# A change to a kernel

A Trainium2 kernel in raw Bass. Each change is traced through the code before it is run; then its result is given, and at the end why.

## The inputs

From the reference program:

~~~python
kernel_name = 'mk_xattn_ffn_d1_seqx_r2_c2380f'
_drawn_inputs = setup_inputs
def setup_inputs(seed: int=0):
    np.random.seed(seed)
    _w = jnp.asarray
    def _rec_inputs():
        import jax
        import jax.numpy as jnp
        _rk = jax.random.key(seed)
        x = -0.0003929 + 0.9999 * jax.random.normal(jax.random.fold_in(_rk, 1), (8, 512, 2048), jnp.float32)
        _lenS = 512 - jax.random.randint(jax.random.fold_in(_rk, 7), (8,), 0, max(1, 512 // 4) + 1, jnp.int32)
        _lenS2 = 512 - jax.random.randint(jax.random.fold_in(_rk, 8), (8,), 0, max(1, 512 // 4) + 1, jnp.int32)
        _ctx_4096P = jax.random.normal(jax.random.fold_in(_rk, 11), (8, 16, 2048), jnp.float32)
        _ctx_4096c = jax.random.dirichlet(jax.random.fold_in(_rk, 511), 0.3 * jnp.ones((16,), jnp.float32), (8, 512))
        _ctx_4096t = jnp.einsum('bsk,bkd->bsd', _ctx_4096c, _ctx_4096P)
        _ctx_4096t = _ctx_4096t * jax.lax.rsqrt(jnp.mean(jnp.square(_ctx_4096t)) + 1e-12) * 0.953939
        ctx_4096 = 2.81802e-05 + 1.00001 * (_ctx_4096t + 0.3 * jax.random.normal(jax.random.fold_in(_rk, 611), (8, 512, 2048), jnp.float32))
        return (x, ctx_4096)
    x, ctx_4096 = _rec_inputs()
    def _L0_xattn_setup():
        import jax, jax.numpy as jnp
        import numpy as np
        EMB_DIM = 256
        HEADS = 8
        key = jax.random.key(seed)
        kq, kk, kv = jax.random.split(key, 3)
        B, C, N = (8, EMB_DIM, 2048)
        q = jax.random.normal(kq, (B, C, N), dtype=jnp.float32)
        k = jax.random.normal(kk, (B, C, N), dtype=jnp.float32)
        v = jax.random.normal(kv, (B, C, N), dtype=jnp.float32)
        return {'q': q, 'k': k, 'v': v}
    _L0_xattn_all = _L0_xattn_setup()
    _L0_xattn_in = {k: v for k, v in _L0_xattn_all.items() if k in ()}
    del _L0_xattn_all
    def _L0_ffn_setup():
        import jax, jax.numpy as jnp
        import numpy as np
        LORA_SCALE = 16.0 / jnp.sqrt(16.0)
        TOP_K = 2
        key = jax.random.key(seed)
        k1, k2, k3, k4 = jax.random.split(key, 4)
        B_, S, D, O, E, R = (4, 1024, 2048, 2048, 4, 16)
        x = jax.random.normal(k1, (B_, S, D), dtype=jnp.float32)
        router_w = jax.random.normal(k2, (E, D), dtype=jnp.float32) * 0.02
        A = jax.random.normal(k3, (E, R, D), dtype=jnp.float32) * 0.02
        B = jax.random.normal(k4, (O,), dtype=jnp.float32)
        B = jax.random.normal(k4, (E, O, R), dtype=jnp.float32) * 0.02
        return {'x': x, 'router_w': router_w, 'A': A, 'B': B}
    _L0_ffn_all = _L0_ffn_setup()
    _L0_ffn_in = {k: v for k, v in _L0_ffn_all.items() if k in ('router_w', 'A', 'B')}
    del _L0_ffn_all
    return {'x': x, 'ctx_4096': ctx_4096, 'L0_ffn_router_w': _L0_ffn_in['router_w'], 'L0_ffn_A': _L0_ffn_in['A'], 'L0_ffn_B': _L0_ffn_in['B']}
def setup_inputs(seed=0):
    import zlib
    import numpy as np
    out = dict(_drawn_inputs(seed))
    spreads = {}
    factors = {}
    for name, (base, spread) in spreads.items():
        noise = np.random.default_rng([zlib.crc32(name.encode()), seed]).standard_normal(out[name].shape)
        drawn = base * np.exp(spread * noise) if base else spread * noise
        out[name] = jnp.asarray(drawn.astype(out[name].dtype))
    for name, factor in factors.items():
        out[name] = (out[name] * factor).astype(out[name].dtype)
    return out
~~~

## The kernel

This version passes the check below. Parts that the changes do not touch are left out, as marked.

~~~python
from contextlib import ExitStack
import concourse.bass as bass
from concourse import mybir
P = 128
ALU = mybir.AluOpType
ACT = mybir.ActivationFunctionType
AX = mybir.AxisListType
F32 = mybir.dt.float32
F32R = mybir.dt.float32r
BF16 = mybir.dt.bfloat16
EPS = 1e-5
LORA_SCALE = 4.0
G = 4
CH = 4
NCH = G * CH
DH = 64
E = 4
R = 16
ER = E * R
NQ = ER + E + 1
COL_SUM = ER + E
COL_SQ = 72
COL_BEATS = 74
COL_RANK = COL_BEATS + 2 * E * E
COL_GREC = COL_RANK + E
COL_GSCALE = COL_GREC + 2
COL_MID = COL_GSCALE + 2
VW = P + 2
C_IDENT = 0
C_ONES = P
C_ORDER = 2 * P
C_HALF = 2 * P + 2 * E * E
C_WIDTH = C_HALF + 2
def after(eng, sem, value):
    if value > 0:
        eng.wait_ge(sem, value)
def xattn_lora_moe_kernel(nc, x, xt, ctxt, wt, bt, consts, out):
    N = x.shape[-1]
    NT = x.shape[0] * x.shape[1] // P
    NP = NT // 2
    W = N // G
    H2 = N // 2
    assert W == CH * P and N == NCH * P and P == 2 * DH and NT % 2 == 0
    x_rows = x.rearrange("b c n -> (b c) n")
    FIRST = -8
    LAST = 4 * (NT - 1) + 29
    with ExitStack() as stack:
        def sb(name, shape, dt=F32):
            return stack.enter_context(nc.sbuf_tensor(name, shape, dt))
        def bank(name, shape=(P, 512)):
            return stack.enter_context(nc.psum_tensor(name, list(shape), F32))
        def sem(name):
            return stack.enter_context(nc.semaphore(name))
        ctx_sb = sb("ctx_sb", [P, 4, NCH // 2, VW, 2])
        ek_sb = sb("ek_sb", [P, 2, NCH, P])
        x_sb = sb("x_sb", [P, 4, N])
        y_sb = sb("y_sb", [P, 8, NCH, P])
# ... lines 58 to 62 left out
        max_n = sb("max_n", [P, 2, P])
# ... lines 64 to 94 left out
        b_hi = sb("b_hi", [P, N], F32R)
        b_lo = sb("b_lo", [P, N], F32R)
# ... lines 97 to 100 left out
        b_rows = sq_a[:].rearrange("p h n -> p (h n)")
        kv_ps = [bank("kv_ps0"), bank("kv_ps1")]
        raw_ps = [bank("raw_ps0", (P, 2, 256)), bank("raw_ps1", (P, 2, 256))]
        num_ps = bank("num_ps", (P, 2, 512))
        delta_ps = [bank("delta_ps0"), bank("delta_ps1")]
        max_ps = num_ps[:, 0, 3 * P:4 * P]
        ctx_landed = [sem(f"ctx_landed{i}") for i in range(4)]
        x_landed = [sem(f"x_landed{i}") for i in range(4)]
        y_landed = [sem(f"y_landed{i}") for i in range(8)]
        out_stored = [sem(f"out_stored{i}") for i in range(8)]
        last_stored = sem("last_stored")
# ... lines 112 to 115 left out
        kmaxT_done = sem("kmaxT_done")
        kv_done = sem("kv_done")
        num_done = sem("num_done")
        raw_done = sem("raw_done")
# ... lines 120 to 123 left out
        delta_done = sem("delta_done")
# ... lines 125 to 136 left out
        b_hi_made = sem("b_hi_made")
        max_made = sem("max_made")
        kmax_made = sem("kmax_made")
# ... lines 140 to 146 left out
        attn_made = sem("attn_made")
        out_made = sem("out_made")
        b_lo_made = sem("b_lo_made")
# ... lines 150 to 173 left out
        def tile_at(q, offset):
            t, g = divmod(q - offset, 4)
            return (t, g) if 0 <= t < NT else (None, g)
        def pair_at(q, offset):
            p, r = divmod(q - 4 - offset, 8)
            return p if r == 0 and 0 <= p < NP else None
        def delta_at(q):
            p, i = divmod(q - 21, 8)
            return (p, i) if 0 <= p < NP else (None, i)
        def chunks(g):
            return slice(g * CH, (g + 1) * CH)
        def cols(g):
            return slice(g * W, (g + 1) * W)
        def pair_slots(p):
            return slice(2 * (p % 4), 2 * (p % 4) + 2)
        block = stack.enter_context(nc.Block())
        @block.sync
        def _(sp):
            PIECES = 2
            CP = NCH // 2 // PIECES
            XW = N // PIECES
            YC = NCH // PIECES
# ... lines 196 to 205 left out
            def store(t, k):
                c = slice(k * YC, (k + 1) * YC)
                sp.dma_start(out[t, :, c, :].rearrange("p j c -> p (j c)"),
                             y_sb[:, t % 8, c, :].rearrange("p j c -> p (j c)")).then_inc(out_stored[t % 8], 16)
            def store_last(i):
                c = slice(2 * i, 2 * i + 2)
                sp.dma_start(out[NT - 2:NT, :, c, :].rearrange("t p j c -> p t (j c)"),
                             y_sb[:, pair_slots(NP - 1), c, :].rearrange("p t j c -> p t (j c)")
                             ).then_inc(last_stored, 16)
# ... lines 215 to 217 left out
            def quarters_done(q, offset):
                return min(q - offset + 1, 4 * NT)
# ... lines 220 to 231 left out
            STEP = 4 // PIECES
            for q in range(0, 4 * NT + 28, STEP):
                last = q + STEP - 1
                p, r = divmod(q - 26, 8)
                if 0 <= p < NP - 1:
                    t, k = 2 * p + r // STEP % 2, r // (2 * STEP)
                    after(sp, raw_done, quarters_done(q - 1, 7))
                    sp.wait_ge(out_made, 8 * p + 8 // PIECES * (k + 1))
                    store(t, k)
                t, r = divmod(q + 10, 4)
                if 3 <= t < NT:
                    after(sp, num_done, 4 * (t - 4) + r + STEP)
                    load_x(t, r // STEP)
                t, r = divmod(q, 4)
                if 2 <= t < NT:
                    after(sp, raw_done, quarters_done(q, 7))
                    if t >= 8:
                        sp.wait_ge(out_stored[t % 8], 16 * PIECES * (t // 8))
                    load_y(t, r // STEP)
                t, r = divmod(q + 16, 4)
                if t < NT:
                    sp.wait_ge(kv_done, 4 * (t - 4) + r + STEP)
                    load_ctx(t, r // STEP)
            for i in range(8):
                sp.wait_ge(out_made, 8 * (NP - 1) + i + 1)
                store_last(i)
            for k in range(8):
                uses = len(range(k, NT - 2, 8))
                sp.wait_ge(out_stored[k], 16 * PIECES * uses)
            sp.wait_ge(last_stored, 16 * 8)
        @block.gpsimd
        def _(pool):
            def shift(t, g):
                if t is None:
                    return
                if g == 0:
                    pool.wait_ge(row_made, t + 1)
                after(pool, kv_done, 4 * (t - 2) + g + 1)
                pool.tensor_tensor(ek_sb[:, t % 2, chunks(g), :].rearrange("p (a b) c -> p a b c", b=2),
                                   ctx_sb[:, t % 4, 2 * g:2 * g + 2, 1:P + 1, :].rearrange("p a c b -> p a b c"),
                                   kmax_row[:, t % 2, :].unsqueeze(1).unsqueeze(1).to_broadcast([P, 2, 2, P]),
                                   ALU.subtract).then_inc(shifted, 1)
            def add_x(t, g):
                if t is None:
                    return
                if g == 0:
                    pool.wait_ge(y_landed[t % 8], 32 * (t // 8 + 1))
                pool.wait_ge(attn_made, 4 * t + g + 1)
                y = y_sb[:, t % 8, chunks(g), :].rearrange("p j c -> p (j c)")
                pool.tensor_tensor(y, attnT[:, g, :], y, ALU.add).then_inc(x1_made, 1)
            def root1(q):
                t, g = tile_at(q, 0)
                if t is None or g:
                    return
                i = t % 4
                pool.wait_ge(var1e_made, t + 1)
                pool.tensor_tensor(rstd1[:, i:i + 1], var1e[:, i:i + 1], minus_half, ALU.pow).then_inc(rstd1_made, 1)
            def root2(q):
                p = pair_at(q, 13)
                if p is None:
                    return
                pool.wait_ge(negmean2_made, p + 1)
                pool.tensor_tensor(mean_sq[:], negmean2[:], negmean2[:], ALU.mult).then_inc(mean_sq_made, 1)
                pool.wait_ge(ex2_made, p + 1)
                pool.wait_ge(mean_sq_made, p + 1)
                pool.tensor_tensor(var2e[:], ex2[:], mean_sq[:], ALU.subtract).then_inc(var2e_made, 1)
                pool.wait_ge(var2e_made, p + 1)
                pool.tensor_tensor(rstd2[:], var2e[:], minus_half.to_broadcast([P, 2]),
                                   ALU.pow).then_inc(rstd2_made, 1)
# ... lines 301 to 304 left out
                pool.memset(kv_sb[h * DH:(h + 1) * DH, :, den:den + 1], 1.0).then_inc(kv_ones_made, 1)
                pool.wait_ge(kv_ones_made, h + 1)
            pool.wait_ge(cst_landed, 16)
            for q in range(FIRST, LAST + 1):
                root1(q)
                shift(*tile_at(q, -3))
                root2(q)
                add_x(*tile_at(q, 5))
        @block.tensor
        def _(pe):
            def turn_max(q):
                t, g = tile_at(q, -4)
                if t is None or g:
                    return
                pe.wait_ge(max_made, 4 * t + 4)
                after(pe, attn_made, 4 * (t - 3) + 3)
                pe.transpose(max_ps, max_n[:, t % 2, :], ident).then_inc(maxT_done, 1)
            def spread_kmax(q):
                t, g = tile_at(q, -3)
                if t is None or g:
                    return
                pe.wait_ge(kmax_made, t + 1)
                after(pe, kv_copied, 2 * t - 2)
                pe.transpose(kv_ps[t % 2][:, P:2 * P], kmax[:, t % 2:t % 2 + 1].to_broadcast([P, P]),
                             ident).then_inc(kmaxT_done, 1)
# ... lines 330 to 345 left out
            def numerator(t, g):
                if t is None:
                    return
                if g == 0:
                    pe.wait_ge(kv_copied, 2 * t + 2)
                    pe.wait_ge(kmax_made, min(t + 3, NT))
                if g % 2 == 0:
                    pe.wait_ge(q_made, 2 * t + g // 2 + 1)
                after(pe, attn_made, 4 * t + g)
                for j in range(CH):
                    c = g * CH + j
                    at = j % 2 * 2 * (DH + 1)
                    mm = pe.matmul(num_ps[:, j // 2, at:at + 2 * (DH + 1)], x_sb[:, t % 4, c * P:(c + 1) * P],
                                   kv_sb[:, t % 2, :], start=True, stop=True, skip_group_check=True)
                mm.then_inc(num_done, 1)
            def project(t, g):
                if t is None:
                    return
                p, odd = divmod(t, 2)
                if g == 0:
                    after(pe, lo_made, p - 1)
                    if t == 0:
                        pe.wait_ge(w_centred, 1)
                pe.wait_ge(x1_made, 4 * t + g + 1)
                for j in range(g * CH, (g + 1) * CH):
                    for half in range(2):
                        c = slice(half * DH, (half + 1) * DH)
                        mm = pe.matmul(raw_ps[p % 2][c, odd, 0:NQ], y_sb[:, t % 8, j, c], w_sb[:, j, :],
                                       start=(odd == 0 and j == 0), stop=(j == NCH - 1), skip_group_check=True)
                mm.then_inc(raw_done, 1)
            def fold_squares(q):
                t, g = tile_at(q, 10)
                if t is None or g:
                    return
                pe.wait_ge(sq_made, 2 * t + 2)
                after(pe, kv_copied, 2 * min(t + 2, NT))
                after(pe, row_made, min(t + 4, NT))
                for k in range(NCH // 4):
                    for s in range(4):
                        sq = sq_b if k >= 2 else sq_a[:, t % 2, :]
                        at = (4 * k + s) % 8 * P
                        mm = pe.matmul(kv_ps[(t + 1) % 2][32 * s:32 * s + 32, 2 * P:3 * P], ones[:, 0:32],
                                       sq[:, at:at + P], start=(k == 0), stop=(k == 3), skip_group_check=True)
                mm.then_inc(sq_folded, 1)
            def sum_squares(q):
                t, g = tile_at(q, 12)
                if t is None or g:
                    return
                p, odd = divmod(t, 2)
                pe.wait_ge(sq_summed, t + 1)
                pe.matmul(raw_ps[p % 2][:, odd, COL_SQ:COL_SQ + 2], sq_sum[:, t % 2, :], ones[:, 0:2],
                          start=False, stop=True, skip_group_check=True).then_inc(sq_done, 1)
            def turn_mid(q):
                p = pair_at(q, 15)
                if p is None:
                    return
                pe.wait_ge(mid_made, 2 * p + 2)
                for d in range(2):
                    pe.transpose(raw_ps[p % 2][:, d, COL_MID:COL_MID + P], mid[:, d, :], ident).then_inc(midT_done, 1)
            def delta(p, i):
                if p is None:
                    return
                if i == 0:
                    pe.wait_ge(lo_made, p + 1)
                    if p == 0:
                        pe.wait_ge(b_hi_made, 1)
                        pe.wait_ge(b_lo_made, 4)
                after(pe, out_made, 8 * p + i - 1)
                for k in range(2):
                    j = 2 * i + k
                    to = delta_ps[i % 2][:, k * 2 * P:(k + 1) * 2 * P]
                    pe.matmul(to, b_hi[:, j * P:(j + 1) * P], midT[:, p % 2, :], start=True, stop=False)
                    mm = pe.matmul(to, b_lo[:, j * P:(j + 1) * P], midT[:, p % 2, :], start=False, stop=True)
                mm.then_inc(delta_done, 1)
# ... lines 420 to 424 left out
            pe.wait_ge(cst_landed, 16)
            for _ in range(40):
                pe.transpose(raw_ps[0][:, 0, 0:P], ident, ident)
            for q in range(FIRST, LAST + 1):
                delta(*delta_at(q))
                turn_max(q)
                sum_squares(q)
                if q == 1:
                    sum_w()
                numerator(*tile_at(q, 5))
                spread_kmax(q)
                kv(*tile_at(q, 0))
                project(*tile_at(q, 7))
                fold_squares(q)
                turn_mid(q)
        @block.scalar
        def _(act):
            def spread_row(t):
                if not 0 <= t < NT:
                    return
                act.wait_ge(kmaxT_done, t + 1)
                after(act, shifted, 4 * (t - 1))
                act.activation(kmax_row[:, t % 2, :], kv_ps[t % 2][:, P:2 * P], ACT.Copy).then_inc(row_made, 1)
# ... lines 448 to 460 left out
            def keys(t, h):
                if not 0 <= t < NT:
                    return
                act.wait_ge(shifted, 4 * t + 2 * h + 2)
                k = ek_sb[:, t % 2, 8 * h:8 * h + 8, :].rearrange("p j c -> p (j c)")
                act.activation(k, k, ACT.Exp).then_inc(ek_made, 1)
            def queries(t, h):
                if not 0 <= t < NT:
                    return
                act.wait_ge(nbias1_made, t + 1)
                half = x_sb[:, t % 4, h * H2:(h + 1) * H2]
                act.activation(half, half, ACT.Exp, bias=nbias1[:, t % 4:t % 4 + 1],
                               scale=rstd1[:, t % 4:t % 4 + 1]).then_inc(q_made, 1)
            def square_x1(t, h):
                if not 0 <= t < NT:
                    return
                act.wait_ge(x1_made, 4 * t + 2 * h + 2)
                after(act, sq_folded, t if h else t - 1)
                if t == 0 and h == 0:
                    act.wait_ge(b_lo_made, 4)
                to = sq_b[:] if h else sq_a[:, t % 2, :]
                act.activation(to, y_sb[:, t % 8, 8 * h:8 * h + 8, :].rearrange("p j c -> p (j c)"),
                               ACT.Square).then_inc(sq_made, 1)
            def copy_kv(t):
                if not 0 <= t < NT:
                    return
                act.wait_ge(rz_made, 2 * t + 2)
                after(act, num_done, 4 * (t - 1))
                if t == 0:
                    act.wait_ge(kv_ones_made, 2)
                for h in range(2):
                    d = slice(h * DH, (h + 1) * DH)
                    act.activation(kv_sb[d, t % 2, h * (DH + 1):h * (DH + 1) + DH], kv_ps[t % 2][d, 1:DH + 1], ACT.Copy,
                                   scale=rz[d, t % 2:t % 2 + 1]).then_inc(kv_copied, 1)
            def copy_squares(t):
                if not 0 <= t < NT:
                    return
                act.wait_ge(sq_folded, t + 1)
                after(act, sq_done, t - 1)
                act.activation(sq_sum[:, t % 2, :], kv_ps[(t + 1) % 2][:, 2 * P:3 * P], ACT.Copy,
                               scale=1.0 / 32.0).then_inc(sq_summed, 1)
            def gate_exp(q):
                p = pair_at(q, 14)
                if p is None:
                    return
                act.wait_ge(rstd2_made, p + 1)
                act.wait_ge(below_made, p + 1)
                for d in range(2):
                    act.activation(gexp[:, d, :], below_max[:, d, :], ACT.Exp,
                                   scale=rstd2[:, d:d + 1]).then_inc(gexp_made, 1)
            def mid_high(q):
                p = pair_at(q, 16)
                if p is None:
                    return
                act.wait_ge(midT_done, 2 * p + 2)
                after(act, delta_done, 8 * (p - 1))
                act.activation(midT[:, p % 2, :].rearrange("p (d c) -> p d c", d=2),
                               raw_ps[p % 2][:, :, COL_MID:COL_MID + P], ACT.Copy).then_inc(hi_made, 1)
            act.wait_ge(cst_landed, 16)
            act.activation(junk[:, 0:P], ident, ACT.Exp).then_inc(tables_loaded, 1)
            act.wait_ge(tables_loaded, 1)
            for q in range(FIRST, LAST + 1):
                T, r = divmod(q, 4)
                if r == 0:
                    mid_high(q)
                    square_x1(T - 2, 0)
                    copy_kv(T - 1)
                    sum_x(T + 1)
                if r == 1:
                    keys(T, 1)
                    spread_row(T + 1)
                    square_x1(T - 2, 1)
                    queries(T - 1, 1)
                if r == 2:
                    gate_exp(q)
                    square_x(T + 1)
                if r == 3:
                    copy_squares(T - 2)
                    keys(T + 1, 0)
                    queries(T, 0)
                if q == 2:
                    act.wait_ge(w_summed, 1)
                    act.activation(w_mean[:], raw_ps[1][:, 0, 0:ER + E], ACT.Copy,
                                   scale=1.0 / N).then_inc(w_mean_made, 1)
                if q == 0:
                    act.wait_ge(b_landed, 16)
                    act.activation(b_hi[:], b_rows, ACT.Copy).then_inc(b_hi_made, 1)
        @block.vector
        def _(dve):
            def max_part(t, g):
                if t is None:
                    return
                if g == 0:
                    dve.wait_ge(ctx_landed[t % 4], 32 * (t // 4 + 1))
                    after(dve, maxT_done, t - 1)
                c = slice(g * 32, (g + 1) * 32)
                dve.tensor_reduce(max_n[:, t % 2, c], ctx_sb[:, t % 4, :, 1 + g * 32:33 + g * 32, :].rearrange("p a c b -> p c a b"), AX.XY,
                                  ALU.max).then_inc(max_made, 1)
            def max_whole(q):
                t, g = tile_at(q, -4)
                if t is None or g:
                    return
                dve.wait_ge(maxT_done, t + 1)
                after(dve, num_done, 4 * (t - 3) + 4)
                after(dve, kmaxT_done, t - 1)
                dve.tensor_reduce(kmax[:, t % 2:t % 2 + 1], max_ps, AX.X, ALU.max).then_inc(kmax_made, 1)
            def bn_part(t, g):
                if t is None or t % 2:
                    return
                if g == 0:
                    dve.wait_ge(x_landed[t % 4], 32 * (t // 4 + 1))
                dve.bn_stats(bn_parts[:, t % 4, g, :], x_sb[:, t % 4, cols(g)]).then_inc(bn_parts_made, 1)
            def ln1_mean(q):
                t, g = tile_at(q, -3)
                if t is None or g or t % 2 == 0:
                    return
                dve.wait_ge(x_summed, t // 2 + 1)
                dve.tensor_scalar(negmean1[:, t % 4:t % 4 + 1], x_sum[:, t % 4:t % 4 + 1], -1.0 / N, None,
                                  ALU.mult).then_inc(negmean1_made, 1)
            def ln1_var(q):
                t, g = tile_at(q, -1)
                if t is None or g:
                    return
                i = t % 4
                if t % 2:
                    dve.wait_ge(x_squared, t // 2 + 1)
                    dve.tensor_scalar(var1e[:, i:i + 1], x_sq[:, i:i + 1], 1.0 / N, EPS, ALU.mult,
                                      ALU.add).then_inc(var1e_made, 1)
                else:
                    dve.wait_ge(bn_parts_made, 2 * t + 4)
                    dve.bn_aggr(bn_out[:, i, :], bn_parts[:, i, :, :].rearrange("p g s -> p (g s)")).then_inc(bn_made, 1)
                    dve.wait_ge(bn_made, t // 2 + 1)
                    dve.tensor_scalar(var1e[:, i:i + 1], bn_out[:, i, 1:2], EPS, None, ALU.add).then_inc(var1e_made, 1)
            def ln1_bias(q):
                t, g = tile_at(q, 1)
                if t is None or g:
                    return
                i = t % 4
                dve.wait_ge(rstd1_made, t + 1)
                if t % 2:
                    dve.tensor_scalar(nbias1[:, i:i + 1], negmean1[:, i:i + 1], rstd1[:, i:i + 1], None,
                                      ALU.mult).then_inc(nbias1_made, 1)
                else:
                    dve.tensor_scalar(nbias1[:, i:i + 1], bn_out[:, i, 0:1], rstd1[:, i:i + 1], -1.0, ALU.mult,
                                      ALU.mult).then_inc(nbias1_made, 1)
            def kv_recip(q):
                t, g = tile_at(q, 4)
                if t is None or g:
                    return
                dve.wait_ge(kv_done, 4 * t + 4)
                after(dve, kv_copied, 2 * t - 2)
                for h in range(2):
                    d = slice(h * DH, (h + 1) * DH)
                    den = h * (DH + 1)
                    dve.reciprocal(rz[d, t % 2:t % 2 + 1], kv_ps[t % 2][d, den:den + 1]).then_inc(rz_made, 1)
            heads = num_ps[:, :, 0:4 * (DH + 1)].rearrange("p b (k w) -> p b k w", w=DH + 1)
            def normalise(t, g):
                if t is None:
                    return
                dve.wait_ge(num_done, 4 * t + g + 1)
                dve.reciprocal(rden[:], heads[:, :, :, DH]).then_inc(rden_made, 1)
                dve.wait_ge(rden_made, 4 * t + g + 1)
                after(dve, x1_made, 4 * (t - 1) + g + 1)
                dve.tensor_tensor(attnT[:, g, :].rearrange("p (b k d) -> p b k d", b=2, d=DH),
                                  heads[:, :, :, 0:DH], rden[:].unsqueeze(3).to_broadcast([P, 2, CH, DH]),
                                  ALU.mult).then_inc(attn_made, 1)
            def add_delta(p, i):
                if p is None:
                    return
                dve.wait_ge(delta_done, 8 * p + i + 1)
                y = y_sb[:, pair_slots(p), 2 * i:2 * i + 2, :]
                dve.tensor_tensor(y, delta_ps[i % 2][:].rearrange("p (j t c) -> p t j c", j=2, t=2), y,
                                  ALU.add).then_inc(out_made, 1)
            def gate_centre(p):
                raw = raw_ps[p % 2]
                dve.wait_ge(raw_done, 8 * p + 8)
                dve.wait_ge(sq_done, 2 * p + 2)
                dve.tensor_scalar(negmean2[:], raw[:, :, COL_SUM], -1.0 / N, None, ALU.mult).then_inc(negmean2_made, 1)
                dve.tensor_scalar(ex2[:], raw[:, :, COL_SQ], 1.0 / N, EPS, ALU.mult, ALU.add).then_inc(ex2_made, 1)
# ... lines 640 to 648 left out
            def centre_weights():
                dve.wait_ge(w_mean_made, 1)
                w = w_sb[:, :, 0:ER + E]
                dve.tensor_tensor(w, w, w_mean[:].unsqueeze(1).to_broadcast([P, NCH, ER + E]),
                                  ALU.subtract).then_inc(w_centred, 1)
            def beats(p):
                return raw_ps[p % 2][:, :, COL_BEATS:COL_BEATS + 2 * E * E].rearrange("p t (i j) -> p t i j", i=E)
            def gate_beats(p, part):
                dve.wait_ge(logits_made, p + 1)
                them = raw_ps[p % 2][:, :, ER:ER + E].unsqueeze(2).to_broadcast([P, 2, E, E])
                it = logits[:].unsqueeze(3).to_broadcast([P, 2, E, E])
                dve.tensor_tensor(beats(p)[:, :, :, part * E:(part + 1) * E], them, it,
                                  ALU.is_ge if part else ALU.is_gt).then_inc(beats_made, 1)
            def gate_mask(p):
                dve.wait_ge(beats_made, 2 * p + 2)
                dve.tensor_tensor(beats_m[:].rearrange("p t i j -> p t (i j)"),
                                  raw_ps[p % 2][:, :, COL_BEATS:COL_BEATS + 2 * E * E],
                                  order_mask.unsqueeze(1).to_broadcast([P, 2, 2 * E * E]),
                                  ALU.mult).then_inc(beats_masked, 1)
            def rank(p):
                return raw_ps[p % 2][:, :, COL_RANK:COL_RANK + E]
            def gate_rank(p):
                dve.wait_ge(beats_masked, p + 1)
                dve.tensor_reduce(rank(p), beats_m[:], AX.X, ALU.add).then_inc(rank_made, 1)
# ... lines 673 to 691 left out
            def gate_mid(p):
                dve.wait_ge(gates_made, p + 1)
                after(dve, midT_done, 2 * p)
                for d in range(2):
                    dve.tensor_tensor(
                        mid[:, d, :].rearrange("p (k e r) -> p k e r", k=2, e=E),
                        raw_ps[p % 2][:, d, 0:ER].rearrange("p (e r) -> p e r", e=E).unsqueeze(1)
                        .to_broadcast([P, 2, E, R]),
                        gates[:, d, :].unsqueeze(1).unsqueeze(3).to_broadcast([P, 2, E, R]),
                        ALU.mult).then_inc(mid_made, 1)
            def mid_low(q):
                p = pair_at(q, 16)
                if p is None:
                    return
                dve.wait_ge(hi_made, p + 1)
                rows = slice(ER, 2 * ER)
                low = midT[rows, p % 2, :].rearrange("p (d c) -> p d c", d=2)
                dve.tensor_tensor(low, raw_ps[p % 2][rows, :, COL_MID:COL_MID + P], low.bitcast(F32),
                                  ALU.subtract).then_inc(lo_made, 1)
            for q in range(FIRST, LAST + 1):
                early = q < 0
                if early:
                    max_whole(q)
                a, b, c = pair_at(q, 13), pair_at(q, 14), pair_at(q, 15)
                if b is not None:
                    gate_beats(b, 0)
                if c is not None:
                    gate_mid(c)
                max_part(*tile_at(q, -8))
                kv_recip(q)
                if a is not None:
                    gate_centre(a)
                if b is not None:
                    gate_beats(b, 1)
                    gate_mask(b)
                mid_low(q)
                bn_part(*tile_at(q, -5))
                add_delta(*delta_at(q))
                if a is not None:
                    gate_logits(a)
                if b is not None:
                    gate_rank(b)
                if not early:
                    max_whole(q)
                normalise(*tile_at(q, 5))
                if a is not None:
                    gate_below(a)
                if b is not None:
                    gate_select(b)
                    gate_sum(b)
                    gate_scale(b)
                ln1_mean(q)
                ln1_var(q)
                ln1_bias(q)
                if q == 4:
                    centre_weights()
                if 0 <= q < 4:
                    if q == 0:
                        dve.wait_ge(b_hi_made, 1)
                    dve.tensor_tensor(b_lo[:, cols(q)], b_rows[:, cols(q)], b_hi[:, cols(q)].bitcast(F32),
                                      ALU.subtract).then_inc(b_lo_made, 1)
_INS = ["x", "ctx_4096", "L0_ffn_router_w", "L0_ffn_A", "L0_ffn_B"]
def _layout(x, ctx, router_w, A, B):
    import numpy as np
# ... lines 756 to 776 left out
def kernel(**inputs):
# ... lines 778 to 784 left out
    for name, a in laid.items():
        a = np.ascontiguousarray(a)
        arrays[f"in_{name}_dram"] = a
        args.append(nc.dram_tensor(f"in_{name}_dram", a.shape, _mybir.dt.from_np(a.dtype), kind="ExternalInput").ap())
    shape = laid["xt"].shape
    args.append(nc.dram_tensor("out_0_dram", shape, _mybir.dt.float32, kind="ExternalOutput").ap())
# ... lines 791 to 795 left out
~~~

## The check

Each version is built for the chip and then run in the instruction-level simulator with its race detector on. The run must end, and the outputs must be finite and agree with the reference within bounds. A version can fail by a data race, a semaphore race, a deadlock, NaN or inf, wrong values, a read of memory that it has not written, or a refusal by the build. The simulator fills memory that was never written with NaN and refuses most reads of bytes that still belong to an earlier tile.

## Change 1, to the kernel above

~~~diff
--- before.py
+++ after.py
@@ -42,8 +42,8 @@
     H2 = N // 2
     assert W == CH * P and N == NCH * P and P == 2 * DH and NT % 2 == 0
     x_rows = x.rearrange("b c n -> (b c) n")
-    FIRST = -8
-    LAST = 4 * (NT - 1) + 29
+    FIRST = -10
+    LAST = 4 * NT + 20
     with ExitStack() as stack:
         def sb(name, shape, dt=F32):
             return stack.enter_context(nc.sbuf_tensor(name, shape, dt))
@@ -102,8 +102,8 @@
         kv_ps = [bank("kv_ps0"), bank("kv_ps1")]
         raw_ps = [bank("raw_ps0", (P, 2, 256)), bank("raw_ps1", (P, 2, 256))]
         num_ps = bank("num_ps", (P, 2, 512))
-        delta_ps = [bank("delta_ps0"), bank("delta_ps1")]
-        max_ps = num_ps[:, 0, 3 * P:4 * P]
+        delta_ps = bank("delta_ps", (P, 2, 512))
+        max_ps = delta_ps[:, 0, 0:P]
         ctx_landed = [sem(f"ctx_landed{i}") for i in range(4)]
         x_landed = [sem(f"x_landed{i}") for i in range(4)]
         y_landed = [sem(f"y_landed{i}") for i in range(8)]
@@ -174,12 +174,17 @@
         def tile_at(q, offset):
             t, g = divmod(q - offset, 4)
             return (t, g) if 0 <= t < NT else (None, g)
-        def pair_at(q, offset):
-            p, r = divmod(q - 4 - offset, 8)
+        def tile_in(q, offset):
+            t, g = divmod(q - offset, 4)
+            return t if g == 0 and 0 <= t < NT else None
+        def pair_in(q, offset):
+            p, r = divmod(q - offset, 8)
             return p if r == 0 and 0 <= p < NP else None
         def delta_at(q):
-            p, i = divmod(q - 21, 8)
+            p, i = divmod(q - 22, 8)
             return (p, i) if 0 <= p < NP else (None, i)
+        def adds_until(q):
+            return max(0, min((q - 22) // 2, 4 * NP))
         def chunks(g):
             return slice(g * CH, (g + 1) * CH)
         def cols(g):
@@ -208,7 +213,7 @@
                 sp.dma_start(out[t, :, c, :].rearrange("p j c -> p (j c)"),
                              y_sb[:, t % 8, c, :].rearrange("p j c -> p (j c)")).then_inc(out_stored[t % 8], 16)
             def store_last(i):
-                c = slice(2 * i, 2 * i + 2)
+                c = slice(4 * i, 4 * i + 4)
                 sp.dma_start(out[NT - 2:NT, :, c, :].rearrange("t p j c -> p t (j c)"),
                              y_sb[:, pair_slots(NP - 1), c, :].rearrange("p t j c -> p t (j c)")
                              ).then_inc(last_stored, 16)
@@ -235,8 +240,8 @@
                 p, r = divmod(q - 26, 8)
                 if 0 <= p < NP - 1:
                     t, k = 2 * p + r // STEP % 2, r // (2 * STEP)
-                    after(sp, raw_done, quarters_done(q - 1, 7))
-                    sp.wait_ge(out_made, 8 * p + 8 // PIECES * (k + 1))
+                    after(sp, raw_done, quarters_done(q - 1, 8))
+                    sp.wait_ge(out_made, 4 * p + 4 // PIECES * (k + 1))
                     store(t, k)
                 t, r = divmod(q + 10, 4)
                 if 3 <= t < NT:
@@ -244,7 +249,7 @@
                     load_x(t, r // STEP)
                 t, r = divmod(q, 4)
                 if 2 <= t < NT:
-                    after(sp, raw_done, quarters_done(q, 7))
+                    after(sp, raw_done, quarters_done(q, 8))
                     if t >= 8:
                         sp.wait_ge(out_stored[t % 8], 16 * PIECES * (t // 8))
                     load_y(t, r // STEP)
@@ -252,13 +257,13 @@
                 if t < NT:
                     sp.wait_ge(kv_done, 4 * (t - 4) + r + STEP)
                     load_ctx(t, r // STEP)
-            for i in range(8):
-                sp.wait_ge(out_made, 8 * (NP - 1) + i + 1)
+            for i in range(4):
+                sp.wait_ge(out_made, 4 * (NP - 1) + i + 1)
                 store_last(i)
             for k in range(8):
                 uses = len(range(k, NT - 2, 8))
                 sp.wait_ge(out_stored[k], 16 * PIECES * uses)
-            sp.wait_ge(last_stored, 16 * 8)
+            sp.wait_ge(last_stored, 16 * 4)
         @block.gpsimd
         def _(pool):
             def shift(t, g):
@@ -279,15 +284,13 @@
                 pool.wait_ge(attn_made, 4 * t + g + 1)
                 y = y_sb[:, t % 8, chunks(g), :].rearrange("p j c -> p (j c)")
                 pool.tensor_tensor(y, attnT[:, g, :], y, ALU.add).then_inc(x1_made, 1)
-            def root1(q):
-                t, g = tile_at(q, 0)
-                if t is None or g:
+            def root1(t):
+                if t is None:
                     return
                 i = t % 4
                 pool.wait_ge(var1e_made, t + 1)
                 pool.tensor_tensor(rstd1[:, i:i + 1], var1e[:, i:i + 1], minus_half, ALU.pow).then_inc(rstd1_made, 1)
-            def root2(q):
-                p = pair_at(q, 13)
+            def root2(p):
                 if p is None:
                     return
                 pool.wait_ge(negmean2_made, p + 1)
@@ -305,23 +308,22 @@
                 pool.memset(kv_sb[h * DH:(h + 1) * DH, :, den:den + 1], 1.0).then_inc(kv_ones_made, 1)
                 pool.wait_ge(kv_ones_made, h + 1)
             pool.wait_ge(cst_landed, 16)
-            for q in range(FIRST, LAST + 1):
-                root1(q)
-                shift(*tile_at(q, -3))
-                root2(q)
-                add_x(*tile_at(q, 5))
+            for q in range(FIRST, LAST + 1, 2):
+                root1(tile_in(q, 2))
+                root2(pair_in(q, 18))
+                for k in range(2):
+                    shift(*tile_at(q + k, -2))
+                    add_x(*tile_at(q + k, 6))
         @block.tensor
         def _(pe):
-            def turn_max(q):
-                t, g = tile_at(q, -4)
-                if t is None or g:
-                    return
-                pe.wait_ge(max_made, 4 * t + 4)
-                after(pe, attn_made, 4 * (t - 3) + 3)
+            def turn_max(t):
+                if t is None:
+                    return
+                pe.wait_ge(max_made, 2 * t + 2)
+                after(pe, out_made, adds_until(4 * t - 4))
                 pe.transpose(max_ps, max_n[:, t % 2, :], ident).then_inc(maxT_done, 1)
-            def spread_kmax(q):
-                t, g = tile_at(q, -3)
-                if t is None or g:
+            def spread_kmax(t):
+                if t is None:
                     return
                 pe.wait_ge(kmax_made, t + 1)
                 after(pe, kv_copied, 2 * t - 2)
@@ -348,7 +350,6 @@
                     return
                 if g == 0:
                     pe.wait_ge(kv_copied, 2 * t + 2)
-                    pe.wait_ge(kmax_made, min(t + 3, NT))
                 if g % 2 == 0:
                     pe.wait_ge(q_made, 2 * t + g // 2 + 1)
                 after(pe, attn_made, 4 * t + g)
@@ -373,9 +374,8 @@
                         mm = pe.matmul(raw_ps[p % 2][c, odd, 0:NQ], y_sb[:, t % 8, j, c], w_sb[:, j, :],
                                        start=(odd == 0 and j == 0), stop=(j == NCH - 1), skip_group_check=True)
                 mm.then_inc(raw_done, 1)
-            def fold_squares(q):
-                t, g = tile_at(q, 10)
-                if t is None or g:
+            def fold_squares(t):
+                if t is None:
                     return
                 pe.wait_ge(sq_made, 2 * t + 2)
                 after(pe, kv_copied, 2 * min(t + 2, NT))
@@ -387,16 +387,14 @@
                         mm = pe.matmul(kv_ps[(t + 1) % 2][32 * s:32 * s + 32, 2 * P:3 * P], ones[:, 0:32],
                                        sq[:, at:at + P], start=(k == 0), stop=(k == 3), skip_group_check=True)
                 mm.then_inc(sq_folded, 1)
-            def sum_squares(q):
-                t, g = tile_at(q, 12)
-                if t is None or g:
+            def sum_squares(t):
+                if t is None:
                     return
                 p, odd = divmod(t, 2)
                 pe.wait_ge(sq_summed, t + 1)
                 pe.matmul(raw_ps[p % 2][:, odd, COL_SQ:COL_SQ + 2], sq_sum[:, t % 2, :], ones[:, 0:2],
                           start=False, stop=True, skip_group_check=True).then_inc(sq_done, 1)
-            def turn_mid(q):
-                p = pair_at(q, 15)
+            def turn_mid(p):
                 if p is None:
                     return
                 pe.wait_ge(mid_made, 2 * p + 2)
@@ -410,10 +408,12 @@
                     if p == 0:
                         pe.wait_ge(b_hi_made, 1)
                         pe.wait_ge(b_lo_made, 4)
-                after(pe, out_made, 8 * p + i - 1)
+                if i % 2 == 0:
+                    after(pe, out_made, 4 * p + i // 2)
+                    after(pe, kmax_made, min((8 * p + i + 22) // 4 + 1, NT))
                 for k in range(2):
                     j = 2 * i + k
-                    to = delta_ps[i % 2][:, k * 2 * P:(k + 1) * 2 * P]
+                    to = delta_ps[:, i % 2, k * 2 * P:(k + 1) * 2 * P]
                     pe.matmul(to, b_hi[:, j * P:(j + 1) * P], midT[:, p % 2, :], start=True, stop=False)
                     mm = pe.matmul(to, b_lo[:, j * P:(j + 1) * P], midT[:, p % 2, :], start=False, stop=True)
                 mm.then_inc(delta_done, 1)
@@ -425,18 +425,22 @@
             pe.wait_ge(cst_landed, 16)
             for _ in range(40):
                 pe.transpose(raw_ps[0][:, 0, 0:P], ident, ident)
-            for q in range(FIRST, LAST + 1):
+            for q in range(FIRST, LAST + 1, 2):
+                turn_max(tile_in(q, -4))
+                numerator(*tile_at(q, 6))
                 delta(*delta_at(q))
-                turn_max(q)
-                sum_squares(q)
-                if q == 1:
+                delta(*delta_at(q + 1))
+                sum_squares(tile_in(q, 12))
+                turn_mid(pair_in(q, 20))
+                if q == 2:
                     sum_w()
-                numerator(*tile_at(q, 5))
-                spread_kmax(q)
-                kv(*tile_at(q, 0))
-                project(*tile_at(q, 7))
-                fold_squares(q)
-                turn_mid(q)
+                spread_kmax(tile_in(q, -4))
+                numerator(*tile_at(q + 1, 6))
+                for k in range(2):
+                    kv(*tile_at(q + k, 0))
+                for k in range(2):
+                    project(*tile_at(q + k, 8))
+                fold_squares(tile_in(q, 10))
         @block.scalar
         def _(act):
             def spread_row(t):
@@ -499,8 +503,7 @@
                 after(act, sq_done, t - 1)
                 act.activation(sq_sum[:, t % 2, :], kv_ps[(t + 1) % 2][:, 2 * P:3 * P], ACT.Copy,
                                scale=1.0 / 32.0).then_inc(sq_summed, 1)
-            def gate_exp(q):
-                p = pair_at(q, 14)
+            def gate_exp(p):
                 if p is None:
                     return
                 act.wait_ge(rstd2_made, p + 1)
@@ -508,8 +511,7 @@
                 for d in range(2):
                     act.activation(gexp[:, d, :], below_max[:, d, :], ACT.Exp,
                                    scale=rstd2[:, d:d + 1]).then_inc(gexp_made, 1)
-            def mid_high(q):
-                p = pair_at(q, 16)
+            def mid_high(p):
                 if p is None:
                     return
                 act.wait_ge(midT_done, 2 * p + 2)
@@ -519,30 +521,28 @@
             act.wait_ge(cst_landed, 16)
             act.activation(junk[:, 0:P], ident, ACT.Exp).then_inc(tables_loaded, 1)
             act.wait_ge(tables_loaded, 1)
-            for q in range(FIRST, LAST + 1):
-                T, r = divmod(q, 4)
-                if r == 0:
-                    mid_high(q)
+            for q in range(FIRST, LAST + 1, 2):
+                T = q // 4
+                if q % 4 == 0:
+                    copy_squares(T - 3)
+                    copy_kv(T - 1)
+                    keys(T, 0)
+                    spread_row(T + 1)
+                    mid_high(pair_in(q, 20))
                     square_x1(T - 2, 0)
-                    copy_kv(T - 1)
+                    queries(T - 1, 0)
                     sum_x(T + 1)
-                if r == 1:
+                else:
                     keys(T, 1)
-                    spread_row(T + 1)
                     square_x1(T - 2, 1)
+                    gate_exp(pair_in(q, 18))
                     queries(T - 1, 1)
-                if r == 2:
-                    gate_exp(q)
                     square_x(T + 1)
-                if r == 3:
-                    copy_squares(T - 2)
-                    keys(T + 1, 0)
-                    queries(T, 0)
-                if q == 2:
+                if q == 4:
                     act.wait_ge(w_summed, 1)
                     act.activation(w_mean[:], raw_ps[1][:, 0, 0:ER + E], ACT.Copy,
                                    scale=1.0 / N).then_inc(w_mean_made, 1)
-                if q == 0:
+                if q == 2:
                     act.wait_ge(b_landed, 16)
                     act.activation(b_hi[:], b_rows, ACT.Copy).then_inc(b_hi_made, 1)
         @block.vector
@@ -553,15 +553,14 @@
                 if g == 0:
                     dve.wait_ge(ctx_landed[t % 4], 32 * (t // 4 + 1))
                     after(dve, maxT_done, t - 1)
-                c = slice(g * 32, (g + 1) * 32)
-                dve.tensor_reduce(max_n[:, t % 2, c], ctx_sb[:, t % 4, :, 1 + g * 32:33 + g * 32, :].rearrange("p a c b -> p c a b"), AX.XY,
-                                  ALU.max).then_inc(max_made, 1)
-            def max_whole(q):
-                t, g = tile_at(q, -4)
-                if t is None or g:
+                c = slice(g * 32, g * 32 + DH)
+                dve.tensor_reduce(max_n[:, t % 2, c],
+                                  ctx_sb[:, t % 4, :, 1 + g * 32:1 + DH + g * 32, :].rearrange("p a c b -> p c a b"),
+                                  AX.XY, ALU.max).then_inc(max_made, 1)
+            def max_whole(t):
+                if t is None:
                     return
                 dve.wait_ge(maxT_done, t + 1)
-                after(dve, num_done, 4 * (t - 3) + 4)
                 after(dve, kmaxT_done, t - 1)
                 dve.tensor_reduce(kmax[:, t % 2:t % 2 + 1], max_ps, AX.X, ALU.max).then_inc(kmax_made, 1)
             def bn_part(t, g):
@@ -570,16 +569,14 @@
                 if g == 0:
                     dve.wait_ge(x_landed[t % 4], 32 * (t // 4 + 1))
                 dve.bn_stats(bn_parts[:, t % 4, g, :], x_sb[:, t % 4, cols(g)]).then_inc(bn_parts_made, 1)
-            def ln1_mean(q):
-                t, g = tile_at(q, -3)
-                if t is None or g or t % 2 == 0:
+            def ln1_mean(t):
+                if t is None or t % 2 == 0:
                     return
                 dve.wait_ge(x_summed, t // 2 + 1)
                 dve.tensor_scalar(negmean1[:, t % 4:t % 4 + 1], x_sum[:, t % 4:t % 4 + 1], -1.0 / N, None,
                                   ALU.mult).then_inc(negmean1_made, 1)
-            def ln1_var(q):
-                t, g = tile_at(q, -1)
-                if t is None or g:
+            def ln1_var(t):
+                if t is None:
                     return
                 i = t % 4
                 if t % 2:
@@ -591,9 +588,8 @@
                     dve.bn_aggr(bn_out[:, i, :], bn_parts[:, i, :, :].rearrange("p g s -> p (g s)")).then_inc(bn_made, 1)
                     dve.wait_ge(bn_made, t // 2 + 1)
                     dve.tensor_scalar(var1e[:, i:i + 1], bn_out[:, i, 1:2], EPS, None, ALU.add).then_inc(var1e_made, 1)
-            def ln1_bias(q):
-                t, g = tile_at(q, 1)
-                if t is None or g:
+            def ln1_bias(t):
+                if t is None:
                     return
                 i = t % 4
                 dve.wait_ge(rstd1_made, t + 1)
@@ -603,9 +599,8 @@
                 else:
                     dve.tensor_scalar(nbias1[:, i:i + 1], bn_out[:, i, 0:1], rstd1[:, i:i + 1], -1.0, ALU.mult,
                                       ALU.mult).then_inc(nbias1_made, 1)
-            def kv_recip(q):
-                t, g = tile_at(q, 4)
-                if t is None or g:
+            def kv_recip(t):
+                if t is None:
                     return
                 dve.wait_ge(kv_done, 4 * t + 4)
                 after(dve, kv_copied, 2 * t - 2)
@@ -627,9 +622,9 @@
             def add_delta(p, i):
                 if p is None:
                     return
-                dve.wait_ge(delta_done, 8 * p + i + 1)
-                y = y_sb[:, pair_slots(p), 2 * i:2 * i + 2, :]
-                dve.tensor_tensor(y, delta_ps[i % 2][:].rearrange("p (j t c) -> p t j c", j=2, t=2), y,
+                dve.wait_ge(delta_done, 8 * p + i + 2)
+                y = y_sb[:, pair_slots(p), 2 * i:2 * i + 4, :]
+                dve.tensor_tensor(y, delta_ps[:].rearrange("p b (j t c) -> p t (b j) c", j=2, t=2), y,
                                   ALU.add).then_inc(out_made, 1)
             def gate_centre(p):
                 raw = raw_ps[p % 2]
@@ -699,8 +694,7 @@
                         .to_broadcast([P, 2, E, R]),
                         gates[:, d, :].unsqueeze(1).unsqueeze(3).to_broadcast([P, 2, E, R]),
                         ALU.mult).then_inc(mid_made, 1)
-            def mid_low(q):
-                p = pair_at(q, 16)
+            def mid_low(p):
                 if p is None:
                     return
                 dve.wait_ge(hi_made, p + 1)
@@ -708,48 +702,42 @@
                 low = midT[rows, p % 2, :].rearrange("p (d c) -> p d c", d=2)
                 dve.tensor_tensor(low, raw_ps[p % 2][rows, :, COL_MID:COL_MID + P], low.bitcast(F32),
                                   ALU.subtract).then_inc(lo_made, 1)
-            for q in range(FIRST, LAST + 1):
-                early = q < 0
-                if early:
-                    max_whole(q)
-                a, b, c = pair_at(q, 13), pair_at(q, 14), pair_at(q, 15)
-                if b is not None:
-                    gate_beats(b, 0)
-                if c is not None:
-                    gate_mid(c)
-                max_part(*tile_at(q, -8))
-                kv_recip(q)
+            for q in range(FIRST, LAST + 1, 2):
+                a, b = pair_in(q, 16), pair_in(q, 18)
+                kv_recip(tile_in(q, 4))
+                max_whole(tile_in(q, -4))
+                ln1_mean(tile_in(q, -2))
+                normalise(*tile_at(q, 6))
+                add_delta(*delta_at(q))
+                normalise(*tile_at(q + 1, 6))
+                mid_low(pair_in(q, 20))
                 if a is not None:
                     gate_centre(a)
                 if b is not None:
-                    gate_beats(b, 1)
-                    gate_mask(b)
-                mid_low(q)
-                bn_part(*tile_at(q, -5))
-                add_delta(*delta_at(q))
+                    gate_rank(b)
+                max_part(*tile_at(q, -8))
                 if a is not None:
                     gate_logits(a)
-                if b is not None:
-                    gate_rank(b)
-                if not early:
-                    max_whole(q)
-                normalise(*tile_at(q, 5))
-                if a is not None:
                     gate_below(a)
+                    gate_beats(a, 0)
+                    gate_beats(a, 1)
+                    gate_mask(a)
                 if b is not None:
                     gate_select(b)
                     gate_sum(b)
                     gate_scale(b)
-                ln1_mean(q)
-                ln1_var(q)
-                ln1_bias(q)
+                    gate_mid(b)
+                for k in range(2):
+                    bn_part(*tile_at(q + k, -4))
+                ln1_var(tile_in(q, 0))
+                ln1_bias(tile_in(q, 2))
+                if q == 6:
+                    centre_weights()
                 if q == 4:
-                    centre_weights()
-                if 0 <= q < 4:
-                    if q == 0:
-                        dve.wait_ge(b_hi_made, 1)
-                    dve.tensor_tensor(b_lo[:, cols(q)], b_rows[:, cols(q)], b_hi[:, cols(q)].bitcast(F32),
-                                      ALU.subtract).then_inc(b_lo_made, 1)
+                    dve.wait_ge(b_hi_made, 1)
+                    for g in range(4):
+                        dve.tensor_tensor(b_lo[:, cols(g)], b_rows[:, cols(g)], b_hi[:, cols(g)].bitcast(F32),
+                                          ALU.subtract).then_inc(b_lo_made, 1)
 _INS = ["x", "ctx_4096", "L0_ffn_router_w", "L0_ffn_A", "L0_ffn_B"]
 def _layout(x, ctx, router_w, A, B):
     import numpy as np
~~~

### Trace

1. Hunks, in diff order.
 - FIRST/LAST become -10 and 4*NT+20.
 - `delta_ps` becomes one two-bank tensor, and `max_ps` moves from `num_ps` bank 0 to `delta_ps[:, 0, 0:P]`.
 - `tile_in`, `pair_in` and `adds_until` are new, and `delta_at` is offset by 22.
 - SP: `out_made` counts 4 per pair, `raw_done` offset is 8, and there are four last stores.
 - GpSimd: loop step is 2, with shift at -2 and add_x at 6.
 - TensorE: `turn_max` waits on `out_made`, `numerator` loses its `kmax_made` wait, `delta` gains one for even i, and the order changes.
 - ScalarE: the schedule is merged into two phases, with `b_hi` at q=2 and `w_mean` at q=4.
 - VectorE: `max_part` covers 64 columns, `add_delta` covers both banks, the gate stages and waits are regrouped, and `centre_weights` moves to q=6.

2. Loop range. NT = 8*512/128 = 32 and NP = 16. FIRST is even and LAST = 148. The last delta quarters, p=15 with i=6 and 7, fall at q=148 and 149, both issued in step 148. The first `max_part` is at q=-8 and the last `normalise`, t=31 g=3, at q=133. Nothing is cut off.

3. `max_part`. At even q, g is 0 or 2, so c is 0:64 or 64:128, and the context columns are 1:65 or 65:129. VW is 130. There are two increments per tile, matching `pe.wait_ge(max_made, 2 * t + 2)`. All of `max_n` is written before the transpose.

4. Does `turn_max(t)` overwrite `max_ps` before `max_whole(t-1)` reads it? VectorE issues `max_whole(t-1)` at q=4t-8 and the second `max_part(t)` at q=4t-6. The latter increments after the former in that strict FIFO queue, so the `max_made` wait orders this pair.

5. Does `turn_max` overwrite a delta not yet added? At q=24, t=7, `adds_until(24)` = 1, covering the add at q=22. At q=28 it is 3, covering q=22, 24 and 26. The line `after(pe, out_made, adds_until(4 * t - 4))` closes that direction.

6. `add_delta` operands. `y` is [P,2,4,128]. In PSUM, j has stride 256 within a bank and b stride 512, so `(b j)` is one uniform step of 256 with count 4. The output is SBUF and there is one PSUM input. `delta_done` >= 8p+i+2 covers both delta calls of the step. `after(pe, out_made, 4 * p + i // 2)` protects both banks against the previous add. The delta-to-delta reuse holds.

7. Early setup. TensorE sum_w is at q=2, `w_mean` at q=4, `centre_weights` at q=6, and the first `project` at q=8 waits on `w_centred`. `b_hi` is at q=2 and `b_lo` at q=4, and `square_x1(0,0)` at q=8 waits `b_lo_made` 4 before overwriting `b_rows`. The body of sum_w is left out, so its own waits are not judged.

8. Is there a cycle around the first pair?
 - `gate_centre(0)` in VectorE step 16 needs `raw_done` 8 (TensorE step 14) and `sq_done` 2.
 - `sum_squares(1)` in TensorE step 16 needs `sq_summed` 2, from `copy_squares(1)`, first in ScalarE step 16.
 - That needs `fold_squares(1)`, TensorE step 14, which needs `kv_copied` 6 and `row_made` 5, both from ScalarE step 12, and `sq_made` 4 from step 14.
 - `gate_exp(0)` is in ScalarE step 18, `gate_mid(0)` in VectorE step 18, `turn_mid(0)` in TensorE step 20, `mid_high` and `mid_low` in step 20, and delta in step 22.
 Each wait points to an earlier or same-step producer, with no return edge visible.

9. The kv banks. `fold_squares(1)` writes `kv_ps[0]` columns 2P:3P after tile 2 is copied. The next kv into that bank, tile 4 at q=16, is issued after `sum_squares(1)`, which waits for the copy. TensorE and ScalarE are thus kept apart there.

10. New sharing: can `delta` overwrite `max_ps` before `max_whole` reads it? The intended protection is `after(pe, kmax_made, min((8 * p + i + 22) // 4 + 1, NT))`. `tile_in(q, -4)` gives t = q/4 + 1 when q is a multiple of 4, and `max_whole(t)` raises `kmax_made` to t+1 = q/4 + 2. The wait asks for q//4 + 1, one lower.

11. First trip, q=22, p=0 i=0. The last turn was tile 6 at q=20, whose read brings the count to 7, while the wait asks 22//4+1 = 6. Does another wait cover it? `numerator(4,0)`, issued before delta, waits `attn_made` >= 16. Count 16 is `normalise(3,3)`, in VectorE step 20 after `max_whole(6)`. It covers this trip.

12. Next trip, q=24, p=0 i=2. TensorE issues `turn_max(7)`, `numerator(4,2)`, `delta(0,2)`. `turn_max(7)` writes bank 0 columns 0:128. `delta(0,2)` has i%2=0, so it writes bank 0 columns 0:256 and 256:512. It waits `out_made` 1 (the add at q=22) and `kmax_made` 7 (tile 6). Tile 7's read would make it 8.

13. Does `numerator(4,2)` cover tile 7's read? It waits `q_made` 10 and `attn_made` 18. Count 18 is `normalise(4,1)`, second normalise of VectorE step 22. `max_whole(7)` is in step 24, later in the queue. Count 10 of `q_made` is `queries(4,1)` in ScalarE step 22, whose preceding `spread_row(6)` in step 20 needs only tile 6's maximum. `spread_kmax(7)` does wait `kmax_made` 8, but stands after both deltas in the TensorE step. No printed wait covers the read.

14. Other direction: `max_whole(7)` waits `maxT_done` 8 and `kmaxT_done` 6, neither tied to the delta. The float32r matmul can therefore write `max_ps` before or while VectorE reduces it. The Trainium skill's PSUM page says a TensorE write and a VectorE read of one bank and quadrant at once is a collision that the chip does not arbitrate, even at disjoint columns.

15. Middle and last trips. At q=64, p=5 i=2, the turn is tile 17, the read makes 18, and the wait asks 17. At q=120, p=12 i=2, the turn is tile 31, the read makes 32, and the wait asks 31. The gap recurs for i=2 and i=6 up to q=120. The removed wait in `numerator`, `min(t + 3, NT)`, counted the newest turned tile: at q=4t+5 that is tile t+2, count t+3. The new constant is short by that one.

16. Stores. Pair 0 is stored at q=26, 28, 30 and 32 with `out_made` 2, 2, 4 and 4. `load_y(8)` at q=32 waits `out_stored[0]` 32. The final four stores use chunks 4i:4i+4 and `last_stored` 64. The counts agree.

17. Weighing. Setup, deadlock order, store counts and shapes close. The missing ordering between `max_whole(t)` and the following `delta(p,2)` or `delta(p,6)` is present on every schedule, first at q=24. An overwrite could also corrupt the key maximum, but the unordered access itself comes first. The forecast is a data race on `delta_ps` bank 0.

Verdict before the run: it fails with a data race (chance of passing: 4 in 100).

### Result

The version failed with a data race.

~~~text
PsumBankConflict: PSUM bank conflict (core 0): DVE READ(delta_ps) and the earlier PE WRITE(delta_ps) both use PSUM bank 6, partitions 0-31, and nothing orders them: the earlier instruction is PE instruction #548 and engine DVE is only synchronized with PE instructions through #540.
Prior Instruction I-2080 :  PE Matmult out=[dt.float32@delta_ps_set+256:[[1024, 128], [1, 256]]] in=[dt.float32r@midT_set:[[512, 128], [1, 256]], dt.float32r@b_lo_set+640:[[2048, 128], [1, 128]]] start_tensor_calc=False stop_tensor_calc=True tile_size=(128, 128) tile_position=(0, 0)  update:S[delta_done]++1
Current Instruction I-7318 : DVE TensorReduce wait:S[kmaxT_done]>=6 out=[dt.float32@kmax_set+1:[[2, 128], [1, 1]]] in=[dt.float32@delta_ps_set:[[1024, 128], [1, 128]]] op=AluOpType.max axis=AxisListType.X  update:S[kmax_made]++1
~~~

## Trying a fix

Step 12 found this fault. The DVE read waits `kmaxT_done` 6, so it is `max_whole(7)`; the PE write #548 reads `b_lo` at 640, chunk 5, so it is `delta(0,2)`. Its `kmax_made` wait needs 8, one more than written. Only that constant is short.

~~~diff
--- before.py
+++ after.py
@@ -411,5 +411,5 @@
                 if i % 2 == 0:
                     after(pe, out_made, 4 * p + i // 2)
-                    after(pe, kmax_made, min((8 * p + i + 22) // 4 + 1, NT))
+                    after(pe, kmax_made, min((8 * p + i + 22) // 4 + 2, NT))
                 for k in range(2):
                     j = 2 * i + k
~~~

The wait now counts the newest turned tile for every even i: 7 at q=22, 8 at q=24, capped at 32. `max_whole(7)` stands before `add_delta` in VectorE step 24 and needs only `turn_max(7)`, issued before `delta(0,2)`, and older work, so no cycle appears. Odd i writes bank 1 behind the same wait. A fault in the rest of the new schedule, or in left-out lines, could still have been hidden. A pass is expected. Chance of passing: 88 in 100.

The patched version passed the check.

The patched version passed, which confirms the short count; it was not run on a chip. The patch cures the fault: every even-i `delta` follows the newest read of `max_ps`, and odd i follows in queue order. It takes away the overlap of `max_whole(t)` beside the `delta` of the same step in bank 0, which is the fault itself. A wait `min(t + 4, NT)` on `kmax_made` in `numerator` at g=2 would be another place; it was not tried.

## Why change 1 failed

The rule is that of the Trainium skill's PSUM page: a TensorE write and a VectorE read of one bank and quadrant at once raise an error and can return wrong data. Before the change `max_ps` lay in `num_ps`, whose next writer `numerator` had `pe.wait_ge(kmax_made, min(t + 3, NT))`. A chip would be exposed whenever the two overlap. Even without an overlap, a `delta` that wrote first would leave its own numbers in columns 0:128, and `max_whole` would reduce those in place of the transposed maxima. Neither was run on a chip.

The trace in hindsight. Steps 10 to 13 decided it, and they hold: the guard is one short, an older `attn_made` wait hides that at q=22, and nothing hides it at q=24. The failing run settles that no left-out wait orders the pair. Step 7 left the waits inside `sum_w` open; the pass of the patched version settles that doubt for the simulator only. The later trips of step 15 were not reported, since the run stopped at the first.

To carry over. When scratch space moves into another PSUM bank, recompute the guard count of the bank's next writer at the step where the newest scratch read is issued, and test the steps on both sides of it, since an older wait may cover one and not the next.
